# Splitting the banded TensorE matmuls into 64-row tiles, interleaving their halves, and spreading the raw boxes over four PSUM pairs

A Trainium2 kernel in raw Bass, reviewed for correctness before it was run.

## The reference

~~~python
import numpy as np
import jax
import jax.numpy as jnp
def _softmax(x, axis=-1):
    return jax.nn.softmax(x, axis=axis)
def _gelu(x):
    return jax.nn.gelu(x, approximate=True)
def _silu(x):
    return jax.nn.silu(x)
def _sigmoid(x):
    return jax.nn.sigmoid(x)
def _layernorm(x, axis=-1, eps=1e-05):
    m = jnp.mean(x, axis=axis, keepdims=True)
    v = jnp.var(x, axis=axis, keepdims=True)
    return (x - m) / jnp.sqrt(v + eps)
def _scatter_add(tgt, idx, src, axis=0):
    return tgt.at[idx].add(src)
def _segment_sum(src, seg, n):
    return jax.ops.segment_sum(src, seg, n)
kernel_name = 'mk_conv_preact_d1_conv_nhwc384_r2_3da043'
def setup_inputs(seed: int=0):
    np.random.seed(seed)
    _w = jnp.asarray
    def _rec_inputs():
        import jax
        import jax.numpy as jnp
        _gk = jax.random.key(seed)
        x = 0.0001064 + 1 * jax.random.normal(jax.random.fold_in(_gk, 1), (2, 128, 128, 192), jnp.float32)
        return x
    x = _rec_inputs()
    def _L0_conv_setup():
        import jax, jax.numpy as jnp
        import numpy as np
        WINDOW = (1, 5, 20)
        FILL = 1.0
        def box_sum(x, axis, w):
            if w == 1:
                return x
            lo = w // 2
            hi = w - lo - 1
            xm = jnp.moveaxis(x, axis, -1)
            shp = xm.shape
            xr = xm.reshape(-1, 1, shp[-1])
            k = jnp.ones((1, 1, w), x.dtype)
            y = jax.lax.conv_general_dilated(xr, k, window_strides=(1,), padding=[(lo, hi)])
            return jnp.moveaxis(y.reshape(shp), -1, axis)
        key = jax.random.key(seed)
        x = jax.random.normal(key, (2, 128, 128, 192), dtype=jnp.float32)
        return {'x': x}
    _L0_conv_all = _L0_conv_setup()
    _L0_conv_in = {k: v for k, v in _L0_conv_all.items() if k in ()}
    del _L0_conv_all
    return {'x': x}
def reference(x):
    import jax
    import jax.numpy as jnp
    def _L0_conv_ref(x):
        import jax, jax.numpy as jnp
        import numpy as np
        WINDOW = (1, 5, 20)
        FILL = 1.0
        def box_sum(x, axis, w):
            if w == 1:
                return x
            lo = w // 2
            hi = w - lo - 1
            xm = jnp.moveaxis(x, axis, -1)
            shp = xm.shape
            xr = xm.reshape(-1, 1, shp[-1])
            k = jnp.ones((1, 1, w), x.dtype)
            y = jax.lax.conv_general_dilated(xr, k, window_strides=(1,), padding=[(lo, hi)])
            return jnp.moveaxis(y.reshape(shp), -1, axis)
        w0, w1, w2 = WINDOW
        s = box_sum(box_sum(x, 1, w0), 2, w1)
        num = box_sum(s * s, 3, w2)
        d = box_sum(box_sum(box_sum(x * x, 1, w0), 2, w1), 3, w2)
        c0 = box_sum(jnp.ones((x.shape[1],), x.dtype), 0, w0)
        c1 = box_sum(jnp.ones((x.shape[2],), x.dtype), 0, w1)
        norm = c0[:, None] * c1[None, :]
        denum = d * norm[None, :, :, None]
        return jnp.nan_to_num(num / denum, nan=FILL)
    def _gn(v, G=32, eps=1e-05):
        B_, H_, W_, C_ = v.shape
        g = v.reshape(B_, H_, W_, G, C_ // G)
        m = jnp.mean(g, axis=(1, 2, 4), keepdims=True)
        s = jnp.var(g, axis=(1, 2, 4), keepdims=True)
        return ((g - m) / jnp.sqrt(s + eps)).reshape(v.shape)
    def _ln_c(v, eps=1e-06):
        m = jnp.mean(v, axis=-1, keepdims=True)
        s = jnp.var(v, axis=-1, keepdims=True)
        return (v - m) / jnp.sqrt(s + eps)
    def _ln_t(v, eps=1e-05):
        m = jnp.mean(v, axis=-1, keepdims=True)
        s = jnp.var(v, axis=-1, keepdims=True)
        return (v - m) / jnp.sqrt(s + eps)
    def _to_tokens(v):
        B_, H_, W_, C_ = v.shape
        return v.reshape(B_, H_ * W_, C_)
    def _from_tokens(t, like):
        return t.reshape(like.shape)
    x = x + _L0_conv_ref(_gn(x))
    return x
_drawn_inputs = setup_inputs
def setup_inputs(seed=0):
    import zlib
    import numpy as np
    out = dict(_drawn_inputs(seed))
    spreads = {}
    factors = {}
    for name, (base, spread) in spreads.items():
        noise = np.random.default_rng([zlib.crc32(name.encode()), seed]).standard_normal(out[name].shape)
        drawn = base * np.exp(spread * noise) if base else spread * noise
        out[name] = jnp.asarray(drawn.astype(out[name].dtype))
    for name, factor in factors.items():
        out[name] = (out[name] * factor).astype(out[name].dtype)
    return out
~~~

## The kernel before

This version passed the check below.

~~~python
from contextlib import ExitStack
import concourse.bass as bass
from concourse import mybir
F32 = mybir.dt.float32
ALU = mybir.AluOpType
ACT = mybir.ActivationFunctionType
AX = mybir.AxisListType
BATCH, ROWS, W, C = 2, 128, 128, 192
GROUPS = 32
GC = C // GROUPS
W_WIN, C_WIN = 5, 20
W_LO = W_WIN // 2
C_LO = C_WIN // 2
C_HI = C_WIN - C_LO - 1
EPS = 1e-5
TINY = 1e-26
PAIR = 2
PCOLS = PAIR * C
CHUNKS = PCOLS // 128
DUO = 2
DROWS = DUO * PAIR
DCOLS = DUO * PCOLS
STEP_DUOS = 2
STEP = STEP_DUOS * DROWS
STEPS = ROWS // STEP
DUOS = ROWS // DROWS
TOTAL = BATCH * DUOS
SPAN = [(max(128 * j - C_HI, 0), min(128 * (j + 1) + C_LO, PCOLS)) for j in range(CHUNKS)]
SPAN_AT = [sum(b - a for a, b in SPAN[:j]) for j in range(CHUNKS + 1)]
SPANS = SPAN_AT[CHUNKS]
RAW = 10
RAW_DUOS = RAW * STEP_DUOS
SLOTS = RAW + STEPS
HOME = (RAW, 0)
LOADS = 8
LOAD_STEPS = STEPS // LOADS
BOX_AHEAD = 2
SQUARE_AHEAD = 3
CENTRE_AHEAD = 4
XC_RING, XC2_RING, U_RING, S2_RING, Q_RING, RATIO_RING = 3, 2, 2, 4, 2, 2
BLOCK = 32
BLOCKS = ROWS // BLOCK
SPB = BLOCK // STEP
LATE_SETS = ((0, 3), (1, 2))
TRIPLES = (2 * BLOCKS, 2 * len(LATE_SETS))
COUNT = tuple(ROWS * GC // n for n in TRIPLES)
SET_FROM = (14, 20)
PER_DUO = (4, 4)
JOIN_AT, MEAN_AT, VAR_AT = 28, 28, 29
EDGES = [(w, W_LO + 1 + min(w, W - 1 - w)) for w in (0, 1, W - 2, W - 1)]
COEFS = 1 + len(EDGES)
WARM, WARMS = 12, 4
def window_ratio_kernel(nc, x, out):
    ctx = ExitStack()
    with ctx:
        sb = lambda name, shape: ctx.enter_context(nc.sbuf_tensor(name, shape, F32))
        ps = lambda name: ctx.enter_context(nc.psum_tensor(name, [128, DUO, 512], F32))
        sem = lambda name: ctx.enter_context(nc.semaphore(name))
        xs = sb("xs", [128, SLOTS * STEP, C])
        xc = sb("xc", [128, XC_RING, DCOLS])
        xc2 = sb("xc2", [128, XC2_RING, DCOLS])
        u = sb("u", [128, U_RING, DCOLS])
        s2 = sb("s2", [128, S2_RING, DCOLS])
        q = sb("q", [128, Q_RING, DCOLS])
        t1 = sb("t1", [128, DCOLS])
        ratio = sb("ratio", [128, RATIO_RING, DCOLS])
        b5 = sb("b5", [128, W])
        b5d = sb("b5d", [128, W])
        b20 = sb("b20", [128, SPANS])
        b20_r = [sb(f"b20_r{b}", [128, SPANS]) for b in range(BATCH)]
        mean_c = [sb(f"mean_c{b}", [128, PAIR, C]) for b in range(BATCH)]
        averager = [sb(f"averager{b}", [128, 128]) for b in range(BATCH)]
        c1_row = sb("c1_row", [128, W])
        coefs = sb("coefs", [128, COEFS])
        offsets = sb("offsets", [128, CHUNKS, COEFS])
        triples = [sb(f"triples{b}", [128, GROUPS, TRIPLES[b], 3]) for b in range(BATCH)]
        dev = sb("dev", [128, GROUPS, TRIPLES[0]])
        mean_sum = sb("mean_sum", [128, GROUPS])
        dev_sum = sb("dev_sum", [128, GROUPS])
        m2_sum = sb("m2_sum", [128, GROUPS])
        ssq_c = sb("ssq_c", [128, PAIR, C])
        inv_var = sb("inv_var", [128, CHUNKS])
        S, U, D, N = ps("S"), ps("U"), ps("D"), ps("N")
        stats_ps = [bank[:, 1, PCOLS:512] for bank in (D, N)]
        mean_ps = [p[:, 0:GROUPS] for p in stats_ps]
        var_ps = [p[:, GROUPS:GROUPS + CHUNKS] for p in stats_ps]
        offsets_ps = S[:, 1, PCOLS:PCOLS + CHUNKS * COEFS]
        loaded0 = [sem(f"loaded0_{j}") for j in range(LOADS)]
        loaded1 = [sem(f"loaded1_{j}") for j in range(len(LATE_SETS))]
        bands_ready = sem("bands_ready")
        b5d_ready = sem("b5d_ready")
        pool_own = sem("pool_own")
        dve_own = sem("dve_own")
        warm = sem("warm")
        raw_in_psum = sem("raw_in_psum")
        raw_kept = sem("raw_kept")
        edges_ready = sem("edges_ready")
        mean_sum_ready = sem("mean_sum_ready")
        mean_in_psum = sem("mean_in_psum")
        offsets_in_psum = sem("offsets_in_psum")
        ssq_ready = sem("ssq_ready")
        var_in_psum = sem("var_in_psum")
        mean_ready = sem("mean_ready")
        b20_ready = sem("b20_ready")
        xc_ready = sem("xc_ready")
        xc2_ready = sem("xc2_ready")
        s_ready = sem("s_ready")
        u_ready = sem("u_ready")
        s2_ready = sem("s2_ready")
        us_ready = sem("us_ready")
        d_ready = sem("d_ready")
        n_ready = sem("n_ready")
        r0_ready = sem("r0_ready")
        q_ready = sem("q_ready")
        t1_ready = sem("t1_ready")
        t2_ready = sem("t2_ready")
        ratio_ready = sem("ratio_ready")
        out_ready = sem("out_ready")
        tail_ready = sem("tail_ready")
        stored = [sem("stored0"), sem("stored1")]
        block = ctx.enter_context(nc.Block())
        def batch(n):
            return n // DUOS
        def is_raw(n):
            return n < RAW_DUOS
        def x_rows(n, duos=1):
            b = batch(n)
            first = HOME[b] * STEP + (n - b * DUOS) * DROWS
            return xs[:, first:first + duos * DROWS, :]
        def x_flat(n):
            return x_rows(n).rearrange("p r c -> p (r c)")
        def raw_box(n, duos=1):
            flat = xs[:, 0:RAW * STEP, :].rearrange("p r c -> p (r c)")
            return flat[:, n * DCOLS:(n + duos) * DCOLS]
        def dram_rows(t, n, duos=1):
            b = batch(n)
            first = (n - b * DUOS) * DROWS
            return t[b, first:first + duos * DROWS, :, :].rearrange("h w c -> w h c")
        def pairs(a):
            return a.rearrange("p (a b) -> p a b", b=PCOLS)
        def in_bank(bank):
            return bank[:, :, 0:PCOLS]
        def wait_loaded1(eng, j):
            eng.wait_ge(loaded1[j], 16 * SPB * len(LATE_SETS[j]))
        @block.sync
        def _(sp):
            for j in range(LOADS):
                n, duos = j * LOAD_STEPS * STEP_DUOS, LOAD_STEPS * STEP_DUOS
                sp.dma_start(x_rows(n, duos), dram_rows(x, n, duos)).then_inc(loaded0[j], 16)
            def load1(t):
                arrived = next(loaded1[j] for j, blocks in enumerate(LATE_SETS) if t // SPB in blocks)
                n = DUOS + STEP_DUOS * t
                sp.dma_start(x_rows(n, STEP_DUOS), dram_rows(x, n, STEP_DUOS)).then_inc(arrived, 16)
            def store(t):
                n = STEP_DUOS * t
                sp.wait_ge(out_ready, n + STEP_DUOS)
                sp.dma_start(dram_rows(out, n, STEP_DUOS), x_rows(n, STEP_DUOS)).then_inc(stored[t % 2], 16)
            for t in range(STEPS):
                if t < RAW:
                    sp.wait_ge(s2_ready, STEP_DUOS * (t + 1))
                    load1(t)
                if 0 < t <= STEPS - RAW:
                    sp.wait_ge(stored[(t - 1) % 2], 16 * ((t - 1) // 2 + 1))
                    load1(RAW + t - 1)
                store(t)
            for t in range(STEPS, BATCH * STEPS - 1):
                store(t)
            last = TOTAL - 1
            sp.wait_ge(out_ready, last)
            sp.dma_start(dram_rows(out, last - 1), x_rows(last - 1)).then_inc(stored[1], 16)
            sp.wait_ge(tail_ready, 1)
            sp.dma_start(dram_rows(out, last), x_rows(last)).then_inc(stored[0], 16)
            sp.wait_ge(stored[0], 16 * (BATCH * STEPS // 2 + 1))
            sp.wait_ge(stored[1], 16 * (BATCH * STEPS // 2))
        @block.gpsimd
        def _(pool):
            own = [0]
            def band(ap, conditions):
                nc.gpsimd.memset(ap, 1.0).then_inc(pool_own, 1)
                own[0] += 1
                for base, channel, pattern in conditions:
                    pool.wait_ge(pool_own, own[0])
                    nc.gpsimd.affine_select(out=ap, in_=ap, compare_op=ALU.is_ge, fill=0.0, base=base,
                                            pattern=pattern, channel_multiplier=channel)\
                      .then_inc(pool_own, 1)
                    own[0] += 1
            def banded(j, r):
                first, end = SPAN[j]
                g0, g1 = max(first, r * C), min(end, (r + 1) * C)
                f0, f1 = max(128 * j, r * C) - 128 * j, min(128 * (j + 1), (r + 1) * C) - 128 * j
                if g0 >= g1 or f0 >= f1:
                    return
                at, cols = SPAN_AT[j] + g0 - first, g1 - g0
                inside = [(g0 - 128 * j + C_HI, -1, [[1, cols]]), (128 * j - g0 + C_LO, 1, [[-1, cols]])]
                row = [(-f0, 1, [[0, cols]])] * (f0 > 0) + [(f1 - 1, -1, [[0, cols]])] * (f1 < 128)
                band(b20[:, at:at + cols], inside + row)
            band(b5[:, :], [(W_LO, -1, [[1, W]]), (W_LO, 1, [[-1, W]])])
            pool.wait_ge(pool_own, own[0])
            nc.gpsimd.memset(averager[0][:, :], 1.0 / (TRIPLES[0] * 128)).then_inc(bands_ready, 1)
            for j in range(CHUNKS):
                for r in range(PAIR):
                    banded(j, r)
            pool.wait_ge(pool_own, own[0])
            nc.gpsimd.memset(averager[1][:, :], 1.0 / (TRIPLES[1] * 128)).then_inc(bands_ready, 1)
            def centre(n):
                b = batch(n)
                if n >= XC_RING:
                    pool.wait_ge(xc2_ready, n - XC_RING + 1)
                    if not is_raw(n - XC_RING):
                        pool.wait_ge(s_ready, n - XC_RING + 1 - RAW_DUOS)
                mean = mean_c[b][:, :, :].rearrange("p r c -> p (r c)").unsqueeze(1).to_broadcast([128, DUO, PCOLS])
                nc.gpsimd.tensor_tensor(pairs(xc[:, n % XC_RING, :]), pairs(x_flat(n)), mean, ALU.subtract)\
                  .then_inc(xc_ready, 1)
            def finish(n):
                pool.wait_ge(ratio_ready, n + 1)
                nc.gpsimd.tensor_tensor(x_flat(n), x_flat(n), ratio[:, n % RATIO_RING, :], ALU.add)\
                  .then_inc(out_ready, 1)
            for j in range(LOADS):
                pool.wait_ge(loaded0[j], 16)
            pool.wait_ge(mean_ready, 1)
            for n in range(CENTRE_AHEAD):
                centre(n)
            for n in range(TOTAL - 1):
                m = n + CENTRE_AHEAD
                if m == DUOS:
                    for j in range(len(LATE_SETS)):
                        wait_loaded1(pool, j)
                    pool.wait_ge(mean_ready, 2)
                if m < TOTAL:
                    centre(m)
                finish(n)
        @block.scalar
        def _(act):
            def keep_raw(n):
                bank = (S, N)[n % 2]
                act.wait_ge(raw_in_psum, n + 1)
                nc.scalar.activation(pairs(raw_box(n)), in_bank(bank), ACT.Copy).then_inc(raw_kept, 1)
            def square_xc(n):
                act.wait_ge(xc_ready, n + 1)
                if n >= XC2_RING:
                    act.wait_ge(u_ready, n - XC2_RING + 1)
                nc.scalar.activation(xc2[:, n % XC2_RING, :], xc[:, n % XC_RING, :], ACT.Square)\
                  .then_inc(xc2_ready, 1)
            def keep_u(n):
                act.wait_ge(u_ready, n + 1)
                if n >= U_RING:
                    act.wait_ge(d_ready, n - U_RING + 1)
                nc.scalar.activation(pairs(u[:, n % U_RING, :]), in_bank(U), ACT.Copy).then_inc(us_ready, 1)
            def square_s(n):
                if n >= S2_RING:
                    act.wait_ge(n_ready, n - S2_RING + 1)
                act.wait_ge(s_ready, n - RAW_DUOS + 1)
                nc.scalar.activation(pairs(s2[:, n % S2_RING, :]), in_bank(S), ACT.Square).then_inc(s2_ready, 1)
            def square_raw(t):
                n = STEP_DUOS * t
                last = n + STEP_DUOS - 1
                if last >= S2_RING:
                    act.wait_ge(n_ready, last - S2_RING + 1)
                source = pairs(raw_box(n, STEP_DUOS))
                to = pairs(s2[:, n % S2_RING:n % S2_RING + STEP_DUOS, :].rearrange("p a b -> p (a b)"))
                for j in range(CHUNKS):
                    chunk = slice(128 * j, 128 * (j + 1))
                    ins = nc.scalar.activation(to[:, :, chunk], source[:, :, chunk], ACT.Square,
                                               bias=offsets[:, j, 0:1])
                ins.then_inc(s2_ready, STEP_DUOS)
            def square_box(n):
                if n >= TOTAL:
                    return
                if not is_raw(n):
                    square_s(n)
                elif n % STEP_DUOS == 0:
                    square_raw(n // STEP_DUOS)
            def take_root(n):
                act.wait_ge(d_ready, n + 1)
                if n >= Q_RING:
                    act.wait_ge(t2_ready, n - Q_RING + 1)
                nc.scalar.activation(pairs(q[:, n % Q_RING, :]), in_bank(D), ACT.Abs_reciprocal_sqrt, bias=-TINY)\
                  .then_inc(r0_ready, 1)
            def square_root(n):
                act.wait_ge(r0_ready, n + 1)
                nc.scalar.activation(q[:, n % Q_RING, :], q[:, n % Q_RING, :], ACT.Square).then_inc(q_ready, 1)
            act.wait_ge(b5d_ready, 1)
            nc.scalar.activation(q[:, 0, 0:1], c1_row[:, 0:1], ACT.Abs_reciprocal_sqrt)
            for n in range(RAW_DUOS):
                keep_raw(n)
            square_xc(0)
            square_xc(1)
            keep_u(0)
            act.wait_ge(edges_ready, 1)
            square_raw(0)
            keep_u(1)
            square_xc(2)
            for n in range(TOTAL):
                take_root(n)
                square_root(n)
                if n + BOX_AHEAD < TOTAL:
                    keep_u(n + BOX_AHEAD)
                if n + SQUARE_AHEAD < TOTAL:
                    square_xc(n + SQUARE_AHEAD)
                square_box(n + BOX_AHEAD)
        @block.tensor
        def _(pe):
            def box5(bank, rows, weights):
                for i in range(DUO):
                    for j in range(CHUNKS):
                        chunk, at = slice(128 * j, 128 * (j + 1)), i * PCOLS + 128 * j
                        mm = nc.tensor.matmul(bank[:, i, chunk], rows[:, at:at + 128], weights[:, :],
                                              start=True, stop=True)
                return mm
            def box20(bank, data, b):
                for i in range(DUO):
                    for j, (first, end) in enumerate(SPAN):
                        at = i * PCOLS + 128 * j
                        mm = nc.tensor.matmul(bank[:, i, first:end], data[:, at:at + 128],
                                              b20_r[b][:, SPAN_AT[j]:SPAN_AT[j + 1]], start=j == 0,
                                              stop=j == CHUNKS - 1, skip_group_check=True)
                return mm
            def box_raw(n):
                if n % (STEP_DUOS * LOAD_STEPS) == 0:
                    pe.wait_ge(loaded0[n // (STEP_DUOS * LOAD_STEPS)], 16)
                if n >= 2:
                    pe.wait_ge(raw_kept, n - 1)
                box5((S, N)[n % 2], x_flat(n), b5).then_inc(raw_in_psum, 1)
            def box_s(n):
                pe.wait_ge(xc_ready, n + 1)
                if is_raw(n - 1):
                    pe.wait_ge(raw_kept, RAW_DUOS)
                else:
                    pe.wait_ge(s2_ready, n)
                box5(S, xc[:, n % XC_RING, :], b5).then_inc(s_ready, 1)
            def box_u(n):
                pe.wait_ge(xc2_ready, n + 1)
                if n:
                    pe.wait_ge(us_ready, n)
                box5(U, xc2[:, n % XC2_RING, :], b5d).then_inc(u_ready, 1)
            def sum_d(n):
                pe.wait_ge(us_ready, n + 1)
                if n:
                    pe.wait_ge(t1_ready, n)
                box20(D, u[:, n % U_RING, :], batch(n)).then_inc(d_ready, 1)
            def sum_n(n):
                pe.wait_ge(s2_ready, n + 1)
                if n:
                    pe.wait_ge(ratio_ready, n)
                else:
                    pe.wait_ge(raw_kept, RAW_DUOS)
                if n == MEAN_AT:
                    average_means(1)
                if n == VAR_AT:
                    average_squares(1)
                box20(N, s2[:, n % S2_RING, :], batch(n)).then_inc(n_ready, 1)
            def average_means(b):
                pe.wait_ge(mean_sum_ready, b + 1)
                return nc.tensor.matmul(mean_ps[b], averager[b][:, :], mean_sum[:, :], start=True, stop=True)
            def average_squares(b):
                pe.wait_ge(ssq_ready, b + 1)
                flat = ssq_c[:, :, :].rearrange("p r c -> p (r c)")
                for j in range(CHUNKS):
                    mm = nc.tensor.matmul(var_ps[b][:, j:j + 1], flat[:, 128 * j:128 * (j + 1)],
                                          averager[0][:, 0:1], start=True, stop=True)
                return mm
            def spread_offsets():
                flat = mean_c[0][:, :, :].rearrange("p r c -> p (r c)")
                for j in range(CHUNKS):
                    mm = nc.tensor.matmul(offsets_ps[:, COEFS * j:COEFS * (j + 1)], flat[0:1, 128 * j:128 * (j + 1)],
                                          coefs[0:1, :], start=True, stop=True)
                return mm
            pe.wait_ge(bands_ready, 1)
            for n in range(RAW_DUOS):
                box_raw(n)
            pe.wait_ge(b5d_ready, 1)
            for k in range(WARMS):
                pe.wait_ge(warm, k + 1)
                for _ in range(WARM):
                    nc.tensor.matmul(U[:, 0, 0:W], b5[:, :], b5d[:, :], start=True, stop=True)
            average_means(0).then_inc(mean_in_psum, 1)
            pe.wait_ge(mean_ready, 1)
            pe.wait_ge(raw_kept, RAW_DUOS)
            spread_offsets().then_inc(offsets_in_psum, 1)
            box_u(0)
            average_squares(0).then_inc(var_in_psum, 1)
            box_u(1)
            pe.wait_ge(bands_ready, 2)
            for n in range(TOTAL):
                if n == 0 or n == DUOS:
                    pe.wait_ge(b20_ready, batch(n) + 1)
                sum_d(n)
                if n + BOX_AHEAD < TOTAL:
                    box_u(n + BOX_AHEAD)
                sum_n(n)
                if n + BOX_AHEAD < TOTAL and not is_raw(n + BOX_AHEAD):
                    box_s(n + BOX_AHEAD)
        @block.vector
        def _(dve):
            own = [0]
            def link(ins):
                own[0] += 1
                ins.then_inc(dve_own, 1)
                dve.wait_ge(dve_own, own[0])
            def measure(b, j, g):
                home = HOME[b] * STEP
                rows = xs[:, home:home + ROWS, g * GC:(g + 1) * GC].rearrange("p (a r) c -> p a r c", r=BLOCK)
                if b:
                    first, second = LATE_SETS[j]
                    rows = rows[:, first:second + 1:second - first, :, :]
                else:
                    rows = rows[:, j, :, :]
                to = triples[b][:, g:g + 1, 2 * j:2 * j + 2, :]
                return nc.vector.bn_stats(to.rearrange("p g a b -> p (g a b)"), rows)
            def sum_triples(b):
                nc.vector.tensor_reduce(mean_sum[:, :], triples[b][:, :, :, 1], AX.X, ALU.add)\
                  .then_inc(mean_sum_ready, 1)
                nc.vector.tensor_reduce(m2_sum[:, :], triples[b][:, :, :, 2], AX.X, ALU.add)
            def spread_mean(b):
                mean_g = mean_ps[b].unsqueeze(2)
                for r in range(PAIR):
                    ins = nc.vector.tensor_copy(mean_c[b][:, r, :].rearrange("p (g c) -> p g c", g=GROUPS),
                                                mean_g.to_broadcast([128, GROUPS, GC]))
                ins.then_inc(mean_ready, 1)
                link(nc.vector.tensor_tensor(dev[:, :, 0:TRIPLES[b]], triples[b][:, :, :, 1],
                                             mean_g.to_broadcast([128, GROUPS, TRIPLES[b]]), ALU.subtract))
            def sum_squares(b):
                d = dev[:, :, 0:TRIPLES[b]]
                by_channel = lambda a: a[:, :].unsqueeze(2).to_broadcast([128, GROUPS, GC])
                link(nc.vector.tensor_tensor(d, d, d, ALU.mult))
                link(nc.vector.tensor_reduce(dev_sum[:, :], d, AX.X, ALU.add))
                for r in range(PAIR):
                    ins = nc.vector.scalar_tensor_tensor(ssq_c[:, r, :].rearrange("p (g c) -> p g c", g=GROUPS),
                                                         by_channel(dev_sum), float(COUNT[b]), by_channel(m2_sum),
                                                         ALU.mult, ALU.add)
                ins.then_inc(ssq_ready, 1)
            def fold_variance(b):
                link(nc.vector.tensor_scalar(inv_var[:, :], var_ps[b], 1.0 / COUNT[0], EPS, ALU.mult, ALU.add))
                link(nc.vector.reciprocal(inv_var[:, :], inv_var[:, :]))
                for j in range(CHUNKS):
                    cols = slice(SPAN_AT[j], SPAN_AT[j + 1])
                    ins = nc.vector.tensor_scalar(b20_r[b][:, cols], b20[:, cols], inv_var[:, j:j + 1], None, ALU.mult)
                ins.then_inc(b20_ready, 1)
            def mend_edges():
                link(nc.vector.tensor_copy(offsets[:, :, :].rearrange("p a b -> p (a b)"), offsets_ps))
                boxes = raw_box(0, RAW_DUOS).rearrange("p (n j w) -> p n j w", j=CHUNKS, w=128)
                half = len(EDGES) // 2
                for first, w in ((1, 0), (1 + half, W - half)):
                    edge = boxes[:, :, :, w:w + half]
                    add = offsets[:, :, first:first + half].unsqueeze(1).to_broadcast([128, RAW_DUOS * DUO, CHUNKS, half])
                    ins = nc.vector.tensor_tensor(edge, edge, add, ALU.add)
                ins.then_inc(edges_ready, 1)
            def quotient(n, before_ratio=None):
                dve.wait_ge(q_ready, n + 1)
                if n:
                    dve.wait_ge(ratio_ready, n)
                nc.vector.scalar_tensor_tensor(pairs(t1[:, :]), in_bank(D), -TINY, pairs(q[:, n % Q_RING, :]),
                                               ALU.add, ALU.mult).then_inc(t1_ready, 1)
                dve.wait_ge(n_ready, n + 1)
                nc.vector.scalar_tensor_tensor(in_bank(N), in_bank(N), TINY, pairs(q[:, n % Q_RING, :]),
                                               ALU.add, ALU.mult).then_inc(t2_ready, 1)
                if before_ratio:
                    before_ratio()
                dve.wait_ge(t1_ready, n + 1)
                dve.wait_ge(t2_ready, n + 1)
                if n >= RATIO_RING:
                    dve.wait_ge(out_ready, n - RATIO_RING + 1)
                nc.vector.scalar_tensor_tensor(pairs(ratio[:, n % RATIO_RING, :]), pairs(t1[:, :]), 2.0, in_bank(N),
                                               ALU.add, ALU.mult).then_inc(ratio_ready, 1)
            link(nc.vector.memset(c1_row[:, :], float(W_WIN)))
            for w, c1 in EDGES:
                ins = nc.vector.memset(c1_row[:, w:w + 1], float(c1))
            link(ins)
            nc.vector.memset(coefs[:, 0:1], -float(W_WIN))
            for i, (_, c1) in enumerate(EDGES):
                ins = nc.vector.memset(coefs[:, 1 + i:2 + i], float(W_WIN - c1))
            link(ins)
            dve.wait_ge(bands_ready, 1)
            nc.vector.scalar_tensor_tensor(b5d[:, :], b5[:, :], -1.0, c1_row[:, :], ALU.mult, ALU.mult)\
              .then_inc(b5d_ready, 1)
            for j in range(BLOCKS):
                for load in range(j * LOADS // BLOCKS, (j + 1) * LOADS // BLOCKS):
                    dve.wait_ge(loaded0[load], 16)
                for g in range(GROUPS):
                    ins = measure(0, j, g)
                    if j == BLOCKS - 1 and g % (GROUPS // WARMS) == 0:
                        ins.then_inc(warm, 1)
            link(ins)
            sum_triples(0)
            dve.wait_ge(mean_in_psum, 1)
            spread_mean(0)
            sum_squares(0)
            dve.wait_ge(offsets_in_psum, 1)
            dve.wait_ge(raw_kept, RAW_DUOS)
            mend_edges()
            dve.wait_ge(bands_ready, 2)
            dve.wait_ge(var_in_psum, 1)
            fold_variance(0)
            late = [(j, g) for j in range(len(LATE_SETS)) for g in range(GROUPS)]
            for n in range(TOTAL - 1):
                if n == JOIN_AT:
                    for j, g in late:
                        ins = measure(1, j, g)
                    late = []
                    link(ins)
                    sum_triples(1)
                quotient(n, before_ratio=(lambda: (spread_mean(1), sum_squares(1))) if n == MEAN_AT else
                         (lambda: fold_variance(1)) if n == VAR_AT else None)
                for j in range(len(LATE_SETS)):
                    if n == SET_FROM[j]:
                        wait_loaded1(dve, j)
                take = [(j, g) for j, g in late if n >= SET_FROM[j]][:max(
                    [PER_DUO[j] for j in range(len(LATE_SETS)) if n >= SET_FROM[j]], default=0)]
                for j, g in take:
                    ins = measure(1, j, g)
                late = late[len(take):]
            n = TOTAL - 1
            quotient(n)
            dve.wait_ge(ratio_ready, n + 1)
            nc.vector.tensor_tensor(x_flat(n), x_flat(n), ratio[:, n % RATIO_RING, :], ALU.add).then_inc(tail_ready, 1)
def kernel(x):
    import numpy as np
    import concourse.bacc as bacc
    from concourse.bass_utils import run_bass_kernel_spmd
    nc = bacc.Bacc("TRN2", target_bir_lowering=False, num_devices=1, dynamic_dma_scratch_size=1024)
    x = np.ascontiguousarray(x)
    x_dram = nc.dram_tensor("x", x.shape, F32, kind="ExternalInput").ap()
    out_dram = nc.dram_tensor("out", x.shape, F32, kind="ExternalOutput").ap()
    window_ratio_kernel(nc, x_dram, out_dram)
    r = run_bass_kernel_spmd(nc, [{"x": x}], core_ids=[0])
    return r.results[0]["out"]
~~~

## The change

Each 128-row banded matmul becomes two 64-row tiles, issued so that the upper and lower row groups write different banks and can run side by side in the array. Each tile streams only the columns its band can reach. The two halves of one accumulation are kept apart by work on other banks: D with U, N with S, raw duos in pairs, and in the prologue the variance matmuls. The raw boxes rotate over all four PSUM pairs so that PE runs further ahead of ScalarE.

~~~diff
--- before.py
+++ after.py
@@ -80,8 +80,9 @@
         m2_sum = sb("m2_sum", [128, GROUPS])
         ssq_c = sb("ssq_c", [128, PAIR, C])
         inv_var = sb("inv_var", [128, CHUNKS])
         S, U, D, N = ps("S"), ps("U"), ps("D"), ps("N")
+        RAW_BANKS = (S, N, D, U)
         stats_ps = [bank[:, 1, PCOLS:512] for bank in (D, N)]
         mean_ps = [p[:, 0:GROUPS] for p in stats_ps]
         var_ps = [p[:, GROUPS:GROUPS + CHUNKS] for p in stats_ps]
         offsets_ps = S[:, 1, PCOLS:PCOLS + CHUNKS * COEFS]
@@ -231,9 +232,9 @@
                 finish(n)
         @block.scalar
         def _(act):
             def keep_raw(n):
-                bank = (S, N)[n % 2]
+                bank = RAW_BANKS[n % len(RAW_BANKS)]
                 act.wait_ge(raw_in_psum, n + 1)
                 nc.scalar.activation(pairs(raw_box(n)), in_bank(bank), ACT.Copy).then_inc(raw_kept, 1)
             def square_xc(n):
                 act.wait_ge(xc_ready, n + 1)
@@ -299,47 +300,57 @@
                     square_xc(n + SQUARE_AHEAD)
                 square_box(n + BOX_AHEAD)
         @block.tensor
         def _(pe):
-            def box5(bank, rows, weights):
-                for i in range(DUO):
-                    for j in range(CHUNKS):
-                        chunk, at = slice(128 * j, 128 * (j + 1)), i * PCOLS + 128 * j
-                        mm = nc.tensor.matmul(bank[:, i, chunk], rows[:, at:at + 128], weights[:, :],
-                                              start=True, stop=True)
+            HALF = 64
+            def tiles(half):
+                for j in range(CHUNKS):
+                    for t in range(2):
+                        yield j, t, (t + half) % 2
+            def box5(bank, rows, weights, half):
+                for j, t, i in tiles(half):
+                    chunk, at = slice(128 * j, 128 * (j + 1)), i * PCOLS + 128 * j
+                    k = slice(HALF * t, HALF * (t + 1))
+                    w0, w1 = max(HALF * t - W_LO, 0), min(HALF * (t + 1) + W_LO, W)
+                    mm = nc.tensor.matmul(bank[:, i, 128 * j + w0:128 * j + w1], rows[k, at:at + 128],
+                                          weights[k, w0:w1], start=j == 0 and half == 0, stop=half == 1,
+                                          skip_group_check=True)
                 return mm
-            def box20(bank, data, b):
-                for i in range(DUO):
-                    for j, (first, end) in enumerate(SPAN):
-                        at = i * PCOLS + 128 * j
-                        mm = nc.tensor.matmul(bank[:, i, first:end], data[:, at:at + 128],
-                                              b20_r[b][:, SPAN_AT[j]:SPAN_AT[j + 1]], start=j == 0,
-                                              stop=j == CHUNKS - 1, skip_group_check=True)
+            def box20(bank, data, b, half):
+                for j, t, i in tiles(half):
+                    at = i * PCOLS + 128 * j
+                    k = slice(HALF * t, HALF * (t + 1))
+                    first = max(128 * j + HALF * t - C_HI, 0)
+                    end = min(128 * j + HALF * (t + 1) + C_LO, PCOLS)
+                    col = SPAN_AT[j] + first - SPAN[j][0]
+                    mm = nc.tensor.matmul(bank[:, i, first:end], data[k, at:at + 128],
+                                          b20_r[b][k, col:col + end - first],
+                                          start=j == 0 and half == 0, stop=half == 1, skip_group_check=True)
                 return mm
             def box_raw(n):
-                if n % (STEP_DUOS * LOAD_STEPS) == 0:
-                    pe.wait_ge(loaded0[n // (STEP_DUOS * LOAD_STEPS)], 16)
-                if n >= 2:
-                    pe.wait_ge(raw_kept, n - 1)
-                box5((S, N)[n % 2], x_flat(n), b5).then_inc(raw_in_psum, 1)
-            def box_s(n):
+                for m in (n, n + 1):
+                    pe.wait_ge(loaded0[m // (STEP_DUOS * LOAD_STEPS)], 16)
+                    if m >= len(RAW_BANKS):
+                        pe.wait_ge(raw_kept, m - len(RAW_BANKS) + 1)
+                for half in range(2):
+                    for m in (n, n + 1):
+                        mm = box5(RAW_BANKS[m % len(RAW_BANKS)], x_flat(m), b5, half)
+                mm.then_inc(raw_in_psum, 2)
+            def wait_s(n):
                 pe.wait_ge(xc_ready, n + 1)
                 if is_raw(n - 1):
                     pe.wait_ge(raw_kept, RAW_DUOS)
                 else:
                     pe.wait_ge(s2_ready, n)
-                box5(S, xc[:, n % XC_RING, :], b5).then_inc(s_ready, 1)
-            def box_u(n):
+            def wait_u(n):
                 pe.wait_ge(xc2_ready, n + 1)
                 if n:
                     pe.wait_ge(us_ready, n)
-                box5(U, xc2[:, n % XC2_RING, :], b5d).then_inc(u_ready, 1)
-            def sum_d(n):
+            def wait_d(n):
                 pe.wait_ge(us_ready, n + 1)
                 if n:
                     pe.wait_ge(t1_ready, n)
-                box20(D, u[:, n % U_RING, :], batch(n)).then_inc(d_ready, 1)
-            def sum_n(n):
+            def wait_n(n):
                 pe.wait_ge(s2_ready, n + 1)
                 if n:
                     pe.wait_ge(ratio_ready, n)
                 else:
@@ -347,9 +358,16 @@
                 if n == MEAN_AT:
                     average_means(1)
                 if n == VAR_AT:
                     average_squares(1)
-                box20(N, s2[:, n % S2_RING, :], batch(n)).then_inc(n_ready, 1)
+            def box_s(n, half):
+                return box5(S, xc[:, n % XC_RING, :], b5, half)
+            def box_u(n, half):
+                return box5(U, xc2[:, n % XC2_RING, :], b5d, half)
+            def sum_d(n, half):
+                return box20(D, u[:, n % U_RING, :], batch(n), half)
+            def sum_n(n, half):
+                return box20(N, s2[:, n % S2_RING, :], batch(n), half)
             def average_means(b):
                 pe.wait_ge(mean_sum_ready, b + 1)
                 return nc.tensor.matmul(mean_ps[b], averager[b][:, :], mean_sum[:, :], start=True, stop=True)
             def average_squares(b):
@@ -365,32 +383,62 @@
                     mm = nc.tensor.matmul(offsets_ps[:, COEFS * j:COEFS * (j + 1)], flat[0:1, 128 * j:128 * (j + 1)],
                                           coefs[0:1, :], start=True, stop=True)
                 return mm
             pe.wait_ge(bands_ready, 1)
-            for n in range(RAW_DUOS):
+            for n in range(0, RAW_DUOS, 2):
                 box_raw(n)
             pe.wait_ge(b5d_ready, 1)
+            pe.wait_ge(raw_kept, RAW_DUOS)
             for k in range(WARMS):
                 pe.wait_ge(warm, k + 1)
                 for _ in range(WARM):
                     nc.tensor.matmul(U[:, 0, 0:W], b5[:, :], b5d[:, :], start=True, stop=True)
             average_means(0).then_inc(mean_in_psum, 1)
             pe.wait_ge(mean_ready, 1)
-            pe.wait_ge(raw_kept, RAW_DUOS)
             spread_offsets().then_inc(offsets_in_psum, 1)
-            box_u(0)
-            average_squares(0).then_inc(var_in_psum, 1)
-            box_u(1)
+            wait_u(0)
+            for n in range(BOX_AHEAD):
+                if n:
+                    wait_u(n)
+                box_u(n, 0)
+                if n == 0:
+                    average_squares(0).then_inc(var_in_psum, 1)
+                else:
+                    average_squares(0)
+                box_u(n, 1).then_inc(u_ready, 1)
             pe.wait_ge(bands_ready, 2)
             for n in range(TOTAL):
+                m = n + BOX_AHEAD
                 if n == 0 or n == DUOS:
                     pe.wait_ge(b20_ready, batch(n) + 1)
-                sum_d(n)
-                if n + BOX_AHEAD < TOTAL:
-                    box_u(n + BOX_AHEAD)
-                sum_n(n)
-                if n + BOX_AHEAD < TOTAL and not is_raw(n + BOX_AHEAD):
-                    box_s(n + BOX_AHEAD)
+                wait_d(n)
+                if m < TOTAL and not is_raw(m):
+                    wait_u(m)
+                    sum_d(n, 0)
+                    box_u(m, 0)
+                    sum_d(n, 1).then_inc(d_ready, 1)
+                    box_u(m, 1).then_inc(u_ready, 1)
+                    wait_n(n)
+                    wait_s(m)
+                    sum_n(n, 0)
+                    box_s(m, 0)
+                    sum_n(n, 1).then_inc(n_ready, 1)
+                    box_s(m, 1).then_inc(s_ready, 1)
+                elif m < TOTAL:
+                    wait_u(m)
+                    wait_n(n)
+                    sum_d(n, 0)
+                    box_u(m, 0)
+                    sum_n(n, 0)
+                    sum_d(n, 1).then_inc(d_ready, 1)
+                    box_u(m, 1).then_inc(u_ready, 1)
+                    sum_n(n, 1).then_inc(n_ready, 1)
+                else:
+                    wait_n(n)
+                    sum_d(n, 0)
+                    sum_n(n, 0)
+                    sum_d(n, 1).then_inc(d_ready, 1)
+                    sum_n(n, 1).then_inc(n_ready, 1)
         @block.vector
         def _(dve):
             own = [0]
             def link(ins):
~~~

## The check

The check is the build for the chip, then a run in the instruction-level simulator with its race detector on. The run must end, and the outputs must be finite and agree with the reference within bounds. The ways it can end:

A. it passes
B. a data race: two accesses to the same memory (SBUF, PSUM or DRAM) that nothing orders, a PSUM bank conflict among them
C. a semaphore race: a wait that different increments can meet, or an increment or clear that is not ordered with a wait and can change what the wait sees
D. deadlock or hang: instructions wait on each other for ever, whether the build finds the cycle, the simulator stops, or the run times out
E. NaN or inf turns up in an output or on the way
F. wrong values: finite, but they differ from the reference by more than the check allows
G. a read of memory that was never written or still holds another tile's data, or an access out of bounds
H. the build refuses the kernel: no space, an operand or instruction that the hardware rules do not allow, or a check of the builder such as low-precision accumulation
I. the chip stops the program with an error

## The review, before the run

**Tile geometry: safe.** `tiles(half)` gives (t=0, bank 0), (t=1, bank 1) in half 0 and the swap in half 1, so each bank receives both row halves once.
- box5: rows 0–63 reach columns 0–65, and rows 64–127 reach 62–127. This matches `w0, w1`.
- box20: row f feeds f−9 to f+10. The tile span 128j+64t−9 to 128j+64t+74 agrees, and `col` stays inside chunk j's span.
- Both operands start at partition 0 or 64.

**Accumulation bits: safe.** `start=j==0 and half==0` fires once per bank, on the first matmul issued there. Later tiles overwrite clear columns and add on the overlaps. Every output covers 128 partitions, so the per-quadrant rule in the Trainium skill's "PSUM — Partial Sum Buffer" does no harm. `average_means(1)` and `average_squares(1)` run in `wait_n` at n=28 and 29, in the first branch, with no N group open.

**Row tiles sharing a bank: safe.** Opposite row tiles of one bank are always separated by another group or by full-height matmuls.

**Raw phase: safe.**
- `raw_in_psum` rises by 2 per pair, so `keep_raw(n)` sees at least n+1.
- For the pair (4,5), PE needs `raw_kept` ≥ 2, which follows the first pair.
- `raw_kept` ≥ 20 is now waited for before the warm matmuls overwrite U and before `average_means(0)` enters D.

**Deadlock: none found.**
- In the raw branch, PE trip n needs `xc2_ready` ≥ n+3, `us_ready` ≥ n+2, `s2_ready` ≥ n+1 and `ratio_ready` ≥ n. ScalarE trips up to n−1 and DVE quotient n−1 supply these, needing only PE trips up to n−1.
- `wait_s(m)` now precedes `sum_n(n)`. It needs `s2_ready` ≥ n+2, from `square_s(n+1)` in ScalarE trip n−1, which needs `box_s(n+1)` from PE trip n−1.
- Final counts hold: u, d and n reach 64, and s reaches 44.

**Ring reuse: safe.** The increments for xc, xc2, u and s2 sit on the last matmul of half 1.

**Prologue variance matmuls: least trusted.** The loop over `range(BOX_AHEAD)` calls `average_squares(0)` twice: at n=0 with `.then_inc(var_in_psum, 1)`, and at n=1 bare, as a separator between the halves of `box_u(1)`. Both calls write `var_ps[0]`, three columns of D bank 1.

DVE reads those columns in `fold_variance(0)` after `dve.wait_ge(var_in_psum, 1)`, which the first call satisfies. The second write must therefore be ordered against that read.

PE's waits between the two calls are:
- `wait_u(1)`: `xc2_ready` ≥ 2 and `us_ready` ≥ 1. These come from ScalarE's `square_xc(1)` and `keep_u(0)`, both issued before ScalarE waits for `edges_ready`. Their DVE ancestors at this stage, `mean_ready` through GpSimd and `ssq_ready` through PE among them, come before the variance read.
- `ssq_ready` ≥ 1, which was met before the first call.

DVE's first signal to PE after the read is `b20_ready`. PE waits for it only at n=0 of the main loop, after the second call. In the other direction, no later signal makes DVE wait for the second write. The read and the write are unordered both ways.

Rewriting the same values does not remove the conflict. It is a TensorE write against a VectorE read in one bank and the same quadrants, which that PSUM page describes as a collision. In time the read probably lands about 1 µs earlier, since `keep_u(0)` over 768 elements lies between the two calls. No semaphore enforces that gap. Before the change there was one call, and the next D write waited for `b20_ready`. A separator writing scratch columns in a bank that nothing else is using, or a wait for the fold, would close this.

**Numerics: safe.** Only the order of fp32 additions changes.

Chances: A 8%, B 81%, C 1%, D 2%, E 1%, F 2%, G 1%, H 3%, I 1%.

Forecast: B

## The result

The version failed with a data race.

~~~text
PsumBankConflict: PSUM bank conflict (core 0): PE WRITE(S) and the earlier PE WRITE(S) both use PSUM bank 1, partitions 0-31, and nothing orders them: the earlier instruction is PE instruction #6 and engine PE is only synchronized with PE instructions through #0. PSUM collision: two Tensor Engine matmuls from different row tiles (stationary operands at SBUF partitions 64 and 0, tiling mode 64x128) write the same PSUM bank quadrant (partitions 0-127 and 0-127) without ordering. The PE array runs different row tiles of one tiling mode concurrently; on trn2 this is NRT error 1004 (PSUM_COLLISION) at 4 or more fp32 columns per matmul and silently wrong sums at 1-2 columns. Order the two with a semaphore wait, or put them on different banks. (neuron-cc's scheduler fences such pairs, in a pass concourse does not run; Tile serializes the accesses to each PSUM bank.)
Prior Instruction I-1422 :  PE Matmult out=[dt.float32@S_set+830:[[1024, 128], [1, 66]]] in=[dt.float32@b5_set+8254:[[128, 64], [1, 66]], dt.float32@xs_set+2571904:[[39936, 64], [1, 128]]] start_tensor_calc=False stop_tensor_calc=False tile_size=(64, 128) tile_position=(64, 0) 
Current Instruction I-1429 :  PE Matmult out=[dt.float32@S_set+512:[[1024, 128], [1, 66]]] in=[dt.float32@b5_set:[[128, 64], [1, 66]], dt.float32@xs_set+15744:[[39936, 64], [1, 128]]] start_tensor_calc=False stop_tensor_calc=True tile_size=(64, 128) tile_position=(0, 0) 
~~~

## The repair

A later version passed the same check. Against the failing version:

~~~diff
--- before.py
+++ after.py
@@ -93,6 +93,7 @@
         pool_own = sem("pool_own")
         dve_own = sem("dve_own")
         warm = sem("warm")
+        half_done = sem("half_done")
         raw_in_psum = sem("raw_in_psum")
         raw_kept = sem("raw_kept")
         edges_ready = sem("edges_ready")
@@ -302,21 +303,31 @@
         @block.tensor
         def _(pe):
             HALF = 64
-            def tiles(half):
+            halves = [0]
+            first_half = {}
+            def tiles(bank, half):
+                if half:
+                    pe.wait_ge(half_done, first_half.pop(bank.name))
                 for j in range(CHUNKS):
                     for t in range(2):
                         yield j, t, (t + half) % 2
+            def keep_half(bank, half, mm):
+                if not half:
+                    halves[0] += 1
+                    first_half[bank.name] = halves[0]
+                    mm.then_inc(half_done, 1)
+                return mm
             def box5(bank, rows, weights, half):
-                for j, t, i in tiles(half):
+                for j, t, i in tiles(bank, half):
                     chunk, at = slice(128 * j, 128 * (j + 1)), i * PCOLS + 128 * j
                     k = slice(HALF * t, HALF * (t + 1))
                     w0, w1 = max(HALF * t - W_LO, 0), min(HALF * (t + 1) + W_LO, W)
                     mm = nc.tensor.matmul(bank[:, i, 128 * j + w0:128 * j + w1], rows[k, at:at + 128],
                                           weights[k, w0:w1], start=j == 0 and half == 0, stop=half == 1,
                                           skip_group_check=True)
-                return mm
+                return keep_half(bank, half, mm)
             def box20(bank, data, b, half):
-                for j, t, i in tiles(half):
+                for j, t, i in tiles(bank, half):
                     at = i * PCOLS + 128 * j
                     k = slice(HALF * t, HALF * (t + 1))
                     first = max(128 * j + HALF * t - C_HI, 0)
@@ -325,7 +336,7 @@
                     mm = nc.tensor.matmul(bank[:, i, first:end], data[k, at:at + 128],
                                           b20_r[b][k, col:col + end - first],
                                           start=j == 0 and half == 0, stop=half == 1, skip_group_check=True)
-                return mm
+                return keep_half(bank, half, mm)
             def box_raw(n):
                 for m in (n, n + 1):
                     pe.wait_ge(loaded0[m // (STEP_DUOS * LOAD_STEPS)], 16)
@@ -402,8 +413,6 @@
                 box_u(n, 0)
                 if n == 0:
                     average_squares(0).then_inc(var_in_psum, 1)
-                else:
-                    average_squares(0)
                 box_u(n, 1).then_inc(u_ready, 1)
             pe.wait_ge(bands_ready, 2)
             for n in range(TOTAL):
~~~

## Which parts matter

Each of these was run through the same check:

- only the part of the repair at lines 96 to 96 (from `raw_in_psum = sem("raw_in_psum")`) of the failing version: failed with a data race, as before
- only the part of the repair at lines 405 to 406 (from `else:`) of the failing version: failed with a data race, as before
- the repair without its part at lines 405 to 406 (from `else:`) of the failing version: failed with a data race ("PsumBankConflict: PSUM bank conflict (core 0): PE WRITE(D) and the earlier DVE READ(D) both use PSUM bank 5, partitions 0-31, and nothing orders them: the earlier instruction is DVE instruction #152 and engine PE is only synchronized with DVE instructions through #148. Two engines may not access one 2048-byte PSUM bank within the same 32-partition quadrant at the same time, reads included and whether or not their bytes overlap (here partitions 0-127 on DVE and 0-127 on PE): the bank is one single-ported RAM per partition and the hardware does not arbitra")

## Why

**The first fault.** `tiles(half)` sends row tile t to bank `(t + half) % 2`. Each PSUM bank is therefore written by one 64-row tile in half 0 and by the opposite tile in half 1. Between the halves the failing code issues other matmuls and, in the prologue, a wait on DVE's `ssq_ready`, which does not follow half 0: no increment that PE waits for marks the end of half 0, and no wait on it opens half 1. Issue order keeps the two apart in the program, but the checker does not count it as order between different row tiles.

The message can be placed exactly.
- Prior, I-1422: output `S_set+830` is 512 + 256 + 62, so bank 1, j=2, `w0`=62. Its data offset is 64 × 39936 + 15360 + 640, which is rows 64 and up of raw duo 0. That is t=1, half 0.
- Current, I-1429: output `S_set+512` is bank 1, j=0. Its data offset is 15360 + 384, rows 0 to 63 of the same duo. That is t=0, half 1.

In `box_raw(0)` each half of a duo is six matmuls. "PE instruction #6" is the last matmul of duo 0's half 0. The six of duo 1's half 0 follow (I-1423 to I-1428), and I-1429 opens duo 0's half 1. PE has waited on nothing from itself, hence "synchronized with PE instructions through #0". This is the first pair in the program with the pattern. The interleavings of D with U and N with S, and the prologue `box_u`, share it.

**The repair of it.** `keep_half` puts `half_done` on the last matmul of each half 0 and stores the running count under `bank.name`. `tiles(bank, half)` makes half 1 wait for that count. Counts rise in issue order, so raw duo 0 waits for 1 and duo 1 for 2. This is a real completion order on the producing instruction, so it cures the fault and does not merely hide it. The next group's half 0 in a bank needs nothing new: waits such as `us_ready`, `raw_kept` and `t1_ready` already pass through a consumer of the previous group.

**The second fault.** The `else: average_squares(0)` writes `var_ps[0]` again in D bank 1, after the call that raised `var_in_psum`. The repair without its deletion fails on bank 5, PE write against DVE read. Counting DVE instructions from 1:
- 11 set-up instructions through `b5d`, then 128 `bn_stats`, reach 139;
- `sum_triples` reaches 141, `spread_mean` 144 and `sum_squares` 148;
- `mend_edges` reaches 151, so #152 is `fold_variance(0)`'s `tensor_scalar` reading `var_ps[0]`.

PE is known through #148, the instruction that carries `ssq_ready`. Nothing later from DVE reaches PE before `b20_ready`. Deleting the two lines removes the conflicting write. With `half_done` in place, that write is no longer needed to separate the halves of `box_u(1)`.

**What the runs decide.** Deleting the second call alone fails as before. The semaphore declaration alone also fails as before, as it must, since nothing uses it. The rest of the repair without the deletion moves on to the second race. Both parts are needed, and neither is cosmetic.

**Not settled.** No run shows how many other half boundaries would have been reported, or whether waits on only some of them would pass (not run).

## On a chip

The Trainium skill's "PSUM — Partial Sum Buffer" says that two TensorE writes from different row tiles of one tiling mode into one bank and quadrant raise error 1004 at four or more fp32 columns; these write 66, so harm is possible if they overlap. Nothing shown settles whether the six matmuls between them, or the shorter separators in the prologue, leave an overlap on silicon. The second race is a TensorE write against a VectorE read, which the same page also calls a collision, and it too depends on timing.

## The review in hindsight

The letter was right, but the place it rested on was not what failed first. The review cleared the failing place outright: "Opposite row tiles of one bank are always separated by another group or by full-height matmuls." It took matmuls issued in between as an order. The page it cited states that different row tiles cannot write one bank at the same time and that software must synchronize them. Asking which semaphore orders half 0 against half 1 in `box_raw` would have found none, since `raw_in_psum` is raised only after both halves.

The race it did name is real. The repair without the deletion of the second `average_squares(0)` fails with a PE write against a DVE read in D's bank 5. The tool's #148 and #152 are the `ssq_ready` instruction and the `fold_variance(0)` read, as the review traced. Its step "DVE's first signal to PE after the read is `b20_ready`" decided that part. So the forecast stands on a true fault that the checker reaches only after the first is cured.

## What to carry to other kernels

When a full-height matmul is split into row tiles that accumulate into one PSUM bank, look for a semaphore wait or an explicit drain between the last write of one row tile and the first write of the other. Other matmuls issued in between did not count as order for the checker. A matmul repeated only as a spacer is still a PSUM write: check its bank against every reader released by the first call. When one race is found, go on to the remaining pairs, since this version held two independent ones and each needed its own cure.
